# A change to a kernel

A Trainium2 kernel in raw Bass. Each change is traced through the code before it is run; then its result is given, and at the end why.

## The inputs

From the reference program:

~~~python
kernel_name = 'mk_vit_tower_d1_tok_img1024_r4_ce68cd'
~~~

The reference program's inputs, by name, type and shape:

~~~text
x: float32 [16, 256, 64, 2]
L0_tok_log_dt: float32 [256]
L0_tok_inv_A_real: float32 [256, 64]
L0_tok_A_imag: float32 [256, 64]
L0_tok_B_ri: float32 [256, 64, 2]
L0_attn_norm1_g: float32 [256]
L0_attn_norm1_b: float32 [256]
L0_attn_qkv_w: float32 [768, 256]
L0_attn_proj_w: float32 [256, 256]
L0_attn_proj_b: float32 [256]
L0_attn_norm2_g: float32 [256]
L0_attn_norm2_b: float32 [256]
L0_attn_fc1_w: float32 [1024, 256]
L0_attn_fc1_b: float32 [1024]
L0_attn_fc2_w: float32 [256, 1024]
L0_attn_fc2_b: float32 [256]
L0_ffn_Wq: float32 [256, 256]
L0_ffn_routers: float32 [255, 256]
L0_ffn_leaf_keys: float32 [256, 256]
L0_ffn_leaf_values: float32 [256, 256]
L0_ffn_Wout_w: float32 [256, 256]
L0_ffn_Wout_b: float32 [256]
~~~

## The kernel

This version passes the check below. Parts that the changes do not touch are left out, as marked.

~~~python
from contextlib import ExitStack
import concourse.bass as bass
from concourse import mybir
ALU = mybir.AluOpType
ACT = mybir.ActivationFunctionType
F32 = mybir.dt.float32
F32R = mybir.dt.float32r
P = 128
B, H, N, L = 16, 256, 64, 256
D = L
KD = D // P
HALVES = H // P
# ... lines 13 to 16 left out
CH = 16
SUB = 8
CHUNKS = H // CH
PAIRS = CHUNKS // 2
LOGS = 8
# ... lines 22 to 26 left out
TT = 4
GT = TT * P
GROUPS = B * H // GT
CQ = B // TT
LEVELS = 8
LEAVES = 256
DVE_U = 17
DVE_POWERS = DVE_U + 4 * (LOGS - 1)
DVE_TABLES = DVE_POWERS + 2 + 3 * 6 + 3
# ... lines 36 to 42 left out
CREDIT = 64
def vit_tower(nc, logdt, inv_ar, a_im, b_ri, c_ri, n1g, n1b, qkvT, projT, proj_b, n2g, n2b, fc1T, fc1_b,
              fc2T, fc2_b, wq, routersT, leafT, woutT, wout_b, consts, out):
    with ExitStack() as ctx:
# ... lines 47 to 51 left out
        cursor = [-(-nc.sbuf_base // 32) * 32]
        def sb(name, shape, dt=F32):
            t = nc.alloc_sbuf_tensor_at(name, shape, dt, offset=cursor[0])
            cursor[0] += size(shape)
            return t
# ... lines 57 to 60 left out
        def sem(name):
            s = ctx.enter_context(nc.semaphore(name))
            return s
        def lsem(name):
            s = sem(name)
            sems.append(s)
            return s
        h0 = sb("h0", [P, HALVES, B, D])
# ... lines 69 to 84 left out
        cursor[0] = prods_at
# ... lines 86 to 88 left out
        cursor[0] = shared
# ... lines 90 to 95 left out
        cursor[0] = weights_end
# ... lines 97 to 101 left out
        rest_at = cursor[0]
        cursor[0] = setup_at
# ... lines 104 to 111 left out
        cursor[0] = rest_at
# ... lines 113 to 115 left out
        craw = sb("craw", [P, 2, 2, CH, B])
        wt = sb("wt", [P, 2, CH, B])
        tokev = sb("tokev", [P, 2, CH // 4, P])
# ... lines 119 to 123 left out
        xh = sb("xh", [P, TT, D])
        bst1 = sb("bst1", [P, TT, 6])
        mv1 = sb("mv1", [P, TT, 2])
        pst1 = sb("pst1", [P, 7, TT])
        yh, yl = (sb(f"y{x}", [P, KD, GT], F32R) for x in "hl")
        qe = sb("qe", [P, KD, GT])
        qr = sb("qr", [P, KD, GT])
# ... lines 131 to 134 left out
        kvraw = sb("kvraw", [P, B, KD, P + 1])
        kvs = sb("kvs", [P, KD, P + 1])
        phase1_end = cursor[0]
        tab_at = cursor[0]
        cursor[0] = tab_at
        cursor[0] = phase1_end - size([P, KD, P + 1]) - size([P, B, KD, P + 1])
# ... lines 141 to 145 left out
        assert cursor[0] <= phase1_end
        cursor[0] = weights_end
        qf = sb("qf", [P, KD, TT, P])
        x1 = sb("x1", [P, TT, D])
        att = sb("att", [P, TT, D])
# ... lines 151 to 156 stand in the diff
        gf = sb("gf", [P, 2, GT])
        gh, gl = (sb(f"g{x}", [P, 2, GT], F32R) for x in "hl")
        r2 = sb("r2", [P, 2, TT, D])
# ... lines 160 to 162 left out
        x4Th, x4Tl = (sb(f"x4T{x}", [P, KD, GT], F32R) for x in "hl")
        th = sb("th", [P, TT, LEAVES])
        lpA = sb("lpA", [P, TT, LEAVES // 2])
        lpB = sb("lpB", [P, TT, LEAVES])
        lTh, lTl = (sb(f"lT{x}", [P, KD, GT], F32R) for x in "hl")
        outb = sb("outb", [P, TT, D])
        bst2 = sb("bst2", [P, TT, 6])
        mv2 = sb("mv2", [P, TT, 2])
        pst2 = sb("pst2", [P, 2, TT])
# ... lines 172 to 180 stand in the diff
            return PS[:, b, 0:w]
        h0s = nc.dram_tensor("h0_scratch", [H, B, 2, P], F32, kind="Internal").ap()
        qs = nc.dram_tensor("q_scratch", [KD, P, HALVES, B * P], F32, kind="Internal").ap()
        ld_tab, ld_qkv, ld_const, ld_w2 = sem("ld_tab"), sem("ld_qkv"), sem("ld_const"), sem("ld_w2")
        act_tab, dve_set, pool_set, pe_set = sem("act_tab"), sem("dve_set"), sem("pool_set"), sem("pe_set")
        act_set = sem("act_set")
        cld = [lsem(f"cld{i}") for i in range(2)]
        c2done = lsem("c2done")
        wdone = lsem("wdone")
        vdone = lsem("vdone")
# ... lines 191 to 197 stand in the diff
        qst = [lsem(f"qst{i}") for i in range(KD)]
        kvmm, kvact, kdone = lsem("kvmm"), lsem("kvact"), lsem("kdone")
        ksmm, ksum0, ksum1 = lsem("ksmm"), lsem("ksum0"), lsem("ksum1")
        qfd = lsem("qfd")
        attmm, attdone, attT, attTh, attTl = (lsem(x) for x in ("attmm", "attdone", "attT", "attTh", "attTl"))
        x1done, x1b = lsem("x1done"), lsem("x1b")
        prmm, x2done, v2done, xh2done = (lsem(x) for x in ("prmm", "x2done", "v2done", "xh2done"))
        x2T, x2Thd, x2Tld, r2done = (lsem(x) for x in ("x2T", "x2Thd", "x2Tld", "r2done"))
        f1mm, gact, gldone, f2mm = (lsem(x) for x in ("f1mm", "gact", "gldone", "f2mm"))
        h1done, v4done, x4done, o1done = (lsem(x) for x in ("h1done", "v4done", "x4done", "o1done"))
        x4T, x4Thd, x4Tld, gtmm = (lsem(x) for x in ("x4T", "x4Thd", "x4Tld", "gtmm"))
        thdone, tree, lT, lThd, lTld = (lsem(x) for x in ("thdone", "tree", "lT", "lThd", "lTld"))
        lvmm, outdone, outst = (lsem(x) for x in ("lvmm", "outdone", "outst"))
# ... lines 211 to 213 left out
        def three(pe, dst, ah, al, bh, bl, start, stop, **kw):
            pe.matmul(dst, ah, bh, start=start, stop=False, **kw)
            pe.matmul(dst, al, bh, start=False, stop=False, **kw)
            return pe.matmul(dst, ah, bl, start=False, stop=stop, **kw)
        @block.sync
        def _(sp):
            sp.dma_start(ldt[:, :], logdt.unsqueeze(0).to_broadcast([P, H])).then_inc(ld_tab, 16)
            for r in range(2):
                rows = slice(r * N, (r + 1) * N)
                sp.dma_start(iar[rows, :], inv_ar).then_inc(ld_tab, 16)
                sp.dma_start(aim[rows, :], a_im).then_inc(ld_tab, 16)
                sp.dma_start(btab[rows, 0, :], b_ri[r]).then_inc(ld_tab, 16)
                sp.dma_start(btab[rows, 1, :], b_ri[1 - r]).then_inc(ld_tab, 16)
            sp.dma_start(const[:, :], consts).then_inc(ld_const, 16)
            for n, v in enumerate((n1g, n1b, n2g, n2b)):
                sp.dma_start(nrm[:, n, :], v).then_inc(ld_const, 16)
            sp.dma_start(fc1bias[:, :], fc1_b).then_inc(ld_const, 16)
            sp.dma_start(qkvraw[:, :, :], qkvT.rearrange("(k p) o -> p k o", p=P)).then_inc(ld_qkv, 16)
            for s in sems:
                sp.sem_inc(s, CREDIT)
            def load_c(it, par):
                n = 2 * it + par
                sp.wait_ge(c2done, CREDIT + 2 * (n - 1))
                sp.dma_start(craw[:, par, 0, :, :], c_ri[:, :, bass.ds(n * CH, CH), :].rearrange(
                    "r n h c -> (r n) h c")).then_inc(cld[par], 16)
# ... lines 239 to 249 stand in the diff
                for cq in range(CQ):
# ... lines 251 to 274 stand in the diff
                             (leafraw, leafT), (woutraw, woutT)):
# ... lines 276 to 289 stand in the diff
                    sp.dma_start(qf[:, k, :, :].rearrange("p (h x) t -> p h (x t)", h=HALVES),
                                 qs[k, :, :, bass.ds(g * 2 * P, 2 * P)]).then_inc(qfd, 16)
            def store_out(g):
                sp.wait_ge(outdone, CREDIT + 2 * (g + 1))
# ... lines 294 to 304 stand in the diff
        @block.gpsimd
        def _(pool):
# ... lines 307 to 313 left out
            pool.wait_ge(dve_set, DVE_U)
            link(pool.tensor_copy(Er[:, :, 1], pw[:, 0, 0, :]))
            link(pool.tensor_copy(Ei[:, :, 1], pw[:, 0, 1, :]))
            for j, m in ((1, 2), (2, 4)):
                pool.wait_ge(dve_set, DVE_U + 4 * j)
                wr, wi = (pw[:, j, x, :].unsqueeze(2).to_broadcast([P, H, m]) for x in range(2))
# ... lines 320 to 326 left out
                link(pool.tensor_tensor(ei2, ei2, t, ALU.add))
            assert count[0] == POOL_TABLES, count[0]
            def rotate(it, par):
                n = 2 * it + par
                pool.wait_ge(c2done, CREDIT + 2 * (n + 1))
                ur, ui = (u128[:, x, bass.ds(n * CH, CH)].unsqueeze(2).to_broadcast([P, CH, B]) for x in range(2))
                one, two = (W[:, par, r, :, :, 0] for r in range(2))
                d1, d2 = (W[:, par, r, :, :, 1] for r in range(2))
                k = CREDIT + 6 * n
                pool.wait_ge(wdone, k)
                pool.wait_ge(tokmm, CREDIT + 2 * (n - 1))
                apart(pool)
                pool.tensor_tensor(d1, one, ur, ALU.mult).then_inc(wdone, 1)
                pool.tensor_tensor(wt[:, 0, :, :], two, ui, ALU.mult).then_inc(wdone, 1)
                pool.tensor_tensor(d2, two, ur, ALU.mult).then_inc(wdone, 1)
                pool.tensor_tensor(wt[:, 1, :, :], one, ui, ALU.mult).then_inc(wdone, 1)
                pool.wait_ge(wdone, k + 2)
                pool.tensor_tensor(d1, d1, wt[:, 0, :, :], ALU.add).then_inc(wdone, 1)
                pool.wait_ge(wdone, k + 4)
                pool.tensor_tensor(d2, d2, wt[:, 1, :, :], ALU.subtract).then_inc(wdone, 1)
            def scales(half, cq):
                u = half * CQ + cq
                pool.wait_ge(st1, CREDIT + 8 * (u + 1))
                pool.wait_ge(xh1, CREDIT + 6 * u)
                k = CREDIT + 7 * u
                v = mv1[:, :, 1]
                apart(pool)
                pool.tensor_scalar(pst1[:, 0, :], v, EPS, None, ALU.add).then_inc(r1done, 1)
                pool.wait_ge(r1done, k + 1)
                pool.tensor_tensor(pst1[:, 1, :], pst1[:, 0, :], halfpow[:, :], ALU.pow).then_inc(r1done, 1)
                pool.wait_ge(r1done, k + 2)
                pool.tensor_tensor(pst1[:, 2, :], v, pst1[:, 1, :], ALU.mult).then_inc(r1done, 1)
                pool.wait_ge(r1done, k + 3)
                pool.tensor_tensor(pst1[:, 3, :], pst1[:, 2, :], pst1[:, 1, :], ALU.mult).then_inc(r1done, 1)
                pool.wait_ge(r1done, k + 4)
                apart(pool)
                pool.tensor_scalar(pst1[:, 4, :], pst1[:, 3, :], EPS, None, ALU.add).then_inc(r1done, 1)
                pool.wait_ge(r1done, k + 5)
                pool.tensor_tensor(pst1[:, 5, :], pst1[:, 4, :], halfpow[:, :], ALU.pow).then_inc(r1done, 1)
                pool.wait_ge(r1done, k + 6)
                pool.tensor_tensor(pst1[:, 6, :], pst1[:, 5, :], pst1[:, 1, :], ALU.mult).then_inc(r1done, 1)
            pool.wait_ge(dve_set, DVE_POWERS)
# ... lines 369 to 381 stand in the diff
                pool.wait_ge(x1done, CREDIT + 4 * (g + 1))
                pool.tensor_tensor(x1[:, :, :], x1[:, :, :], rows(pbias), ALU.add).then_inc(x1b, 1)
            def rstd(g, stats, per, mv, pst, used, uses, done):
# ... lines 385 to 387 left out
                pool.tensor_scalar(pst[:, 0, :], mv[:, :, 1], EPS, None, ALU.add).then_inc(done, 1)
                pool.wait_ge(done, CREDIT + 2 * g + 1)
                pool.tensor_tensor(pst[:, 1, :], pst[:, 0, :], halfpow[:, :], ALU.pow).then_inc(done, 1)
            def residual(g):
                pool.wait_ge(h1done, CREDIT + 10 * (g - 1))
                r = r2[:, bass.ds(g % 2, 1), :, :].rearrange("p o t d -> p (o t) d")
                h = h0[:, :, bass.ds(2 * g, 2), :].rearrange("p h c d -> p h (c d)")
                x = x2[:, :, :].rearrange("p (h c) d -> p h (c d)", h=HALVES)
                r_ = r.rearrange("p (h c) d -> p h (c d)", h=HALVES)
                apart(pool)
                pool.tensor_tensor(r_, h, x, ALU.add).then_inc(r2done, 1)
                pool.wait_ge(r2done, CREDIT + 2 * g + 1)
                apart(pool)
                pool.tensor_tensor(r, r, rows(fc2bias), ALU.add).then_inc(r2done, 1)
            def out_bias(g):
                pool.wait_ge(h1done, CREDIT + 10 * (g + 1))
                pool.wait_ge(outdone, CREDIT + 2 * g)
                pool.tensor_tensor(o1[:, :, :], h1[:, :, :], rows(woutbias), ALU.add).then_inc(o1done, 1)
            def turn(it, a, m):
                if a:
                    add_proj_bias(it)
                    rstd(it, x2done, 10, mv2, pst2, xh2done, 4, v2done)
# ... lines 410 to 419 left out
        def _(act):
# ... lines 421 to 423 left out
            def operands(it, par):
                n = 2 * it + par
                act.wait_ge(cld[par], CREDIT + 48 * (it + 1))
                act.wait_ge(tokmm, CREDIT + 2 * (n - 1))
                act.activation(W[:, par, 0, :, :, 0], craw[:, par, 0, :, :], ACT.Copy).then_inc(c2done, 1)
                act.activation(W[:, par, 1, :, :, 0], craw[:, par, 1, :, :], ACT.Copy, scale=sgn[:, 0:1]).then_inc(
                    c2done, 1)
            def token_out(it, par):
                n = 2 * it + par
                act.wait_ge(tokmm, CREDIT + 2 * (n + 1))
                act.wait_ge(h0st[par], CREDIT + 16 * it)
                act.activation(tokev[:, par, :, :], bank(par), ACT.Copy).then_inc(tokout, 1)
            def y_high(half, cq):
                u = half * CQ + cq
                act.wait_ge(yT, CREDIT + u + 1)
                act.wait_ge(kvmm, CREDIT + TT * u)
                for k in range(KD):
                    act.activation(yh[:, k, :], bank(2 + k), ACT.Copy).then_inc(yhd, 1)
            def q_parts(half, cq):
                u = half * CQ + cq
                for o in range(KD):
                    act.wait_ge(qmm, CREDIT + KD * u + o + 1)
                    act.wait_ge(qst[o], CREDIT + 16 * u)
                    act.activation(qe[:, o, :], bank(4 + o), ACT.Exp, bias=qbias[:, o:o + 1]).then_inc(qact, 1)
                    act.activation(qr[:, o, :], bank(4 + o), ACT.Relu, bias=qbias[:, o:o + 1]).then_inc(qact, 1)
            def kv_parts(half, cq):
                u = half * CQ + cq
                for t in range(TT):
                    b = (6, 4, 5, 6)[t]
                    act.wait_ge(kvmm, CREDIT + TT * u + t + 1)
                    act.wait_ge(kdone, CREDIT + TT * u + t - 1)
                    act.wait_ge(ksmm, CREDIT + TT * u + t - 1)
                    act.activation(ke[:, t % 2, :], PS[:, b, 0:D], ACT.Exp).then_inc(kvact, 1)
# ... lines 457 to 486 stand in the diff
            act.activation(fc1h[:, :, :], fc1raw[:, :, :], ACT.Copy).then_inc(act_set, 1)
            act.activation(fc2h[:, :, :], fc2raw[:, :, :], ACT.Copy).then_inc(act_set, 1)
            act.activation(projh[:, :, :], projraw[:, :, :], ACT.Copy).then_inc(act_set, 1)
            act.wait_ge(pe_set, 5)
            for k in range(KD):
                act.activation(gateh[:, k, :], PS[:, 4 + k, 0:LEAVES], ACT.Copy).then_inc(act_set, 1)
# ... lines 493 to 498 stand in the diff
                for k in range(KD):
                    act.activation(dst(k), bank(b + k), ACT.Copy).then_inc(done, 1)
# ... lines 501 to 508 left out
            def turn(it, a, m, f):
# ... lines 510 to 515 left out
                if a:
                    high(lambda k: aTh[:, k, :], 4, attT, it, prmm, it, attTh)
# ... lines 518 to 521 left out
                if f:
                    act.wait_ge(gtmm, CREDIT + it - 1)
                    act.wait_ge(tree, CREDIT + 16 * (it - 2))
                    for b in range(2):
                        act.activation(th[:, 2 * b:2 * b + 2, :], bank(6 + b), ACT.Tanh, scale=0.5).then_inc(
                            thdone, 1)
                mlp(4)
                mlp(5)
                if a:
                    high(lambda k: x2Th[:, bass.ds(par, 1), k, :].rearrange("p o t -> p (o t)"), 4, x2T, it,
# ... lines 532 to 543 left out
        def _(dve):
            count = [0]
            def link(ins):
                count[0] += 1
                ins.then_inc(dve_set, 1)
                dve.wait_ge(dve_set, count[0])
# ... lines 550 to 567 left out
            link(dve.scalar_tensor_tensor(nr, zr, 1.0, omz, ALU.add, ALU.mult))
# ... lines 569 to 571 left out
            assert count[0] == DVE_U, count[0]
# ... lines 573 to 579 left out
            assert count[0] == DVE_POWERS, count[0]
            link(dve.tensor_scalar(X[:, :, 0], btab[:, 0, :], sgn[:, 1:2], None, ALU.mult))
            link(dve.tensor_scalar(Y[:, :, 0], btab[:, 1, :], -2.0, None, ALU.mult))
            for j, m in ((3, 1), (4, 2), (5, 4), (6, 8)):
                wr, wi = (pw[:, j, x, :].unsqueeze(2).to_broadcast([P, H, m]) for x in range(2))
# ... lines 585 to 587 left out
                tt(x_, x_, t, ALU.add)
# ... lines 589 to 593 left out
            assert count[0] == DVE_TABLES, count[0]
            def products(it, par):
                for s in range(2):
                    q = 2 * (2 * it + par) + s
                    dve.wait_ge(tokmm, CREDIT + q - 1)
                    x = X[:, bass.ds(q * SUB, SUB), :].unsqueeze(3).to_broadcast([P, SUB, NA, NE])
                    for r, e in enumerate((Er, Ei)):
# ... lines 601 to 622 stand in the diff
            def y_low(half, cq):
                u = half * CQ + cq
                dve.wait_ge(kvmm, CREDIT + TT * u)
                for k in range(KD):
                    dve.wait_ge(yhd, CREDIT + KD * u + k + 1)
                    dve.tensor_tensor(yl[:, k, :], bank(2 + k), yh[:, k, :].bitcast(F32),
                                      ALU.subtract).then_inc(yld, 1)
            def q_elu(half, cq):
                u = half * CQ + cq
                for o in range(KD):
                    dve.wait_ge(qact, CREDIT + 2 * (KD * u + o + 1))
                    dve.scalar_tensor_tensor(qe[:, o, :], qe[:, o, :], 1.0, qr[:, o, :], ALU.min,
                                             ALU.add).then_inc(qdone, 1)
            def k_elu(half, cq, t):
                n = TT * (half * CQ + cq) + t
                dve.wait_ge(kvact, CREDIT + 3 * n + 2)
                dve.wait_ge(ksmm, CREDIT + n - 1)
                dve.scalar_tensor_tensor(kt[:, t % 2, :], ke[:, t % 2, :], 1.0, kr[:, t % 2, :], ALU.min,
                                         ALU.add).then_inc(kdone, 1)
            def kv_sum(half, cq, t):
                n = TT * (half * CQ + cq) + t
                c = TT * cq + t
                raw = kvraw[:, bass.ds(c, 1), :, :].rearrange("p o k x -> p (o k) x")
# ... lines 646 to 651 left out
                dve.wait_ge(ksum1, k)
                dve.tensor_tensor(kvs[:, :, :], new, raw, ALU.add).then_inc(ksum1, 1)
                dve.wait_ge(ksum1, k + 1)
                m = kvm[:, bass.ds(c, 1), :, :].rearrange("p o k x -> p (o k) x")
                dve.tensor_tensor(m[:, :, 0:P], kvs[:, :, 0:P], mask.unsqueeze(1).to_broadcast([P, KD, P]),
# ... lines 657 to 665 stand in the diff
            dve.wait_ge(pool_set, POOL_TABLES)
            with dve.Fori(0, PAIRS // 2) as it:
                for par in range(2):
                    products(it, par)
            dve.wait_ge(ld_const, 16 * 6)
# ... lines 671 to 676 left out
            assert count[0] == DVE_BCOL
# ... lines 678 to 680 left out
            assert count[0] == DVE_QKV
            dve.wait_ge(act_set, 4)
            tt(qkvl[:, :, :], qkvraw[:, :, :], qkvh[:, :, :].bitcast(F32), ALU.subtract)
# ... lines 684 to 704 stand in the diff
            dve.wait_ge(pe_set, 3)
            tt(fc1bias[:, :], fc1bias[:, :], PS[:, 0, 0:JH], ALU.add)
            for k in range(KD):
                link(dve.tensor_scalar(fc1raw[:, k, :], fc1raw[:, k, :], nrm[:, 2, k:k + 1], None, ALU.mult))
            assert count[0] == DVE_FC1
# ... lines 710 to 715 left out
                tt(gatel[:, k, :], PS[:, 4 + k, 0:LEAVES], gateh[:, k, :].bitcast(F32), ALU.subtract)
            for k in range(KD):
# ... lines 718 to 723 stand in the diff
                dve.wait_ge(attmm, CREDIT + g + 1)
                k = CREDIT + 7 * g
                dve.wait_ge(attdone, k)
                for b in range(3):
                    n = min(3, TT * KD - 3 * b)
                    r = PS[:, 4 + b, 0:n * QW].rearrange("p (r x) -> p r x", x=QW)
                    dve.tensor_scalar(zden[:, 3 * b:3 * b + n, :], r[:, :, P:QW], EPS_ATTN, None,
                                      ALU.add).then_inc(attdone, 1)
# ... lines 732 to 736 left out
                for b in range(3):
                    n = min(3, TT * KD - 3 * b)
                    r = PS[:, 4 + b, 0:n * QW].rearrange("p (r x) -> p r x", x=QW)
                    dve.tensor_tensor(regions[:, 3 * b:3 * b + n, :].rearrange("p r (h e) -> p r h e", h=HPB),
                                      r[:, :, 0:P].rearrange("p r (h e) -> p r h e", h=HPB),
                                      zrec[:, 3 * b:3 * b + n, :].unsqueeze(3).to_broadcast([P, n, HPB, HD]),
                                      ALU.mult).then_inc(attdone, 1)
            def remake_x1(g):
                dve.wait_ge(x2done, CREDIT + 10 * g)
                for t in range(TT):
                    m, r = (mr[:, x, t // 2, bass.ds(2 * g + t % 2, 1)] for x in range(2))
                    dve.tensor_scalar(x1[:, t, :], one_tile(g, t), m, r, ALU.subtract, ALU.mult).then_inc(
                        x1done, 1)
            def low(dst, high, b, used, uses, hdone, g, done):
                dve.wait_ge(used, CREDIT + uses)
                for k in range(KD):
                    dve.wait_ge(hdone, CREDIT + KD * g + k + 1)
                    dve.tensor_tensor(dst(k), bank(b + k), high(k).bitcast(F32), ALU.subtract).then_inc(done, 1)
            def stats(x, bst, mv, done, k):
                dve.wait_ge(done, k)
                for t in range(TT):
                    dve.bn_stats(bst[:, t, :], x[:, t, :]).then_inc(done, 1)
# ... lines 759 to 762 left out
            def residual2(g):
# ... lines 764 to 766 left out
                dve.wait_ge(xh2done, CREDIT + 4 * g)
                for b in range(2):
                    dve.tensor_tensor(x2[:, 2 * b:2 * b + 2, :], PS[:, 4 + b, :].rearrange("p (t d) -> p t d", t=2),
                                      x1[:, 2 * b:2 * b + 2, :], ALU.add).then_inc(x2done, 1)
                stats(x2, bst2, mv2, x2done, CREDIT + 10 * g + 2)
            def normalize(dst, x, mv, pst, g, stats_, scale, used, uses, done):
                dve.wait_ge(stats_, CREDIT + 10 * (g + 1))
                dve.wait_ge(scale, CREDIT + 2 * (g + 1))
                dve.wait_ge(used, CREDIT + uses)
                for t in range(TT):
                    dve.tensor_scalar(dst[:, t, :], x[:, t, :], mv[:, t, 0:1], pst[:, 1, t:t + 1],
                                      ALU.subtract, ALU.mult).then_inc(done, 1)
            def gelu_low(g, j):
                n = JH * g + j
                dve.wait_ge(gact, CREDIT + 2 * (n + 1))
# ... lines 782 to 795 stand in the diff
                    nodes = src[:, :, 0:n]
                    dve.wait_ge(tree, k + 2 * level)
                    dve.scalar_tensor_tensor(pairs[:, :, :, 1], th[:, :, n - 1:2 * n - 1], 1.0, nodes,
                                             ALU.add, ALU.mult).then_inc(tree, 1)
                    dve.wait_ge(tree, k + 2 * level + 1)
                    dve.scalar_tensor_tensor(pairs[:, :, :, 0], nodes, 2.0, pairs[:, :, :, 1],
                                             ALU.mult, ALU.subtract).then_inc(tree, 1)
            def finish(g):
# ... lines 804 to 806 left out
                for b in range(2):
                    dve.tensor_tensor(outb[:, 2 * b:2 * b + 2, :],
                                      PS[:, 6 + b, :].rearrange("p (t d) -> p t d", t=2),
                                      o1[:, 2 * b:2 * b + 2, :], ALU.add).then_inc(outdone, 1)
            def after_mlp(g):
# ... lines 812 to 815 left out
                r = r2[:, bass.ds(g % 2, 1), :, :].rearrange("p o t d -> p (o t) d")
                for b in range(2):
                    dve.tensor_tensor(h1[:, 2 * b:2 * b + 2, :], PS[:, 2 + b, :].rearrange("p (t d) -> p t d", t=2),
                                      r[:, 2 * b:2 * b + 2, :], ALU.add).then_inc(h1done, 1)
                stats(h1, bst4, mv4, h1done, CREDIT + 10 * g + 2)
            def turn(it, a, m, f):
                buf = bass.ds(it % 2, 1)
# ... lines 823 to 833 left out
                if f:
                    low(lambda k: x4Tl[:, k, :], lambda k: x4Th[:, k, :], 6, gtmm, it - 2, x4Thd, it - 2, x4Tld)
# ... lines 836 to 847 stand in the diff
                        4, f1mm, JH * (it - 1), x2Thd, it, x2Tld)
                mlp(6)
# ... lines 850 to 854 left out
                if m:
                    after_mlp(it - 1)
                    normalize(x4, h1, mv4, pst4, it - 1, h1done, v4done, x4T, it - 1, x4done)
            turn(0, True, False, False)
            turn(1, True, True, False)
            with dve.Fori(2, GROUPS) as it:
                turn(it, True, True, True)
            turn(GROUPS, False, True, True)
            turn(GROUPS + 1, False, False, True)
        @block.tensor
        def _(pe):
            def tokens(it, par):
# ... lines 867 to 869 left out
                pe.wait_ge(tokout, CREDIT + n - 1)
                for s in range(2):
                    pe.wait_ge(vdone, CREDIT + 2 * (2 * n + s + 1))
                    for i in range(SUB):
                        h = s * SUB + i
                        rows = slice(32 * (h % 4), 32 * (h % 4) + 32)
                        dst = PS[rows, par, (h // 4) * P:(h // 4 + 1) * P]
                        for r in range(2):
                            w = W[:, par, r, h, :, :].rearrange("p c b -> p (c b)")
                            mm = pe.matmul(dst, w, prods[:, s, r, i, :], start=r == 0, stop=r == 1)
                    mm.then_inc(tokmm, 1)
            def transposes(src, b, done):
# ... lines 882 to 885 left out
            def y_transposes(half, cq):
                u = half * CQ + cq
                pe.wait_ge(xh1, CREDIT + 6 * u + 4)
                pe.wait_ge(yld, CREDIT + KD * u)
                transposes(xh, 2, yT)
            def q_products(half, cq):
                u = half * CQ + cq
                pe.wait_ge(yld, CREDIT + KD * (u + 1))
                pe.wait_ge(yhd, CREDIT + KD * (u + 1))
                for o in range(KD):
                    pe.wait_ge(kvact, CREDIT + 3 * (TT * (u - 1) + 2 + o))
                    for k in range(KD):
                        w = slice(o * P, (o + 1) * P)
                        mm = three(pe, bank(4 + o), qkvh[:, k, w], qkvl[:, k, w], yh[:, k, :], yl[:, k, :],
                                   k == 0, k == KD - 1)
                    mm.then_inc(qmm, 1)
            def kv_products(half, cq, t):
                u = half * CQ + cq
                if t in (0, 3):
                    pe.wait_ge(kvact, CREDIT + 3 * (TT * u + (1 if t else 0)))
                else:
                    pe.wait_ge(qact, CREDIT + 2 * (KD * u + t))
                b = (6, 4, 5, 6)[t]
                pe.matmul(bank(b), onesr[:, :], kvb[:, :], start=True, stop=False)
                for k in range(KD):
                    x = slice(t * P, (t + 1) * P)
                    mm = three(pe, bank(b), yh[:, k, x], yl[:, k, x], qkvh[:, k, D:3 * D], qkvl[:, k, D:3 * D],
                               False, k == KD - 1)
                mm.then_inc(kvmm, 1)
            def kv_sums(half, cq, t):
                n = TT * (half * CQ + cq) + t
                c = TT * cq + t
                pe.wait_ge(kdone, CREDIT + n + 1)
                pe.wait_ge(kvact, CREDIT + 3 * (n + 1))
                if half == 0:
                    pe.wait_ge(ksum0, CREDIT + c)
                else:
                    pe.wait_ge(ksum1, CREDIT + 3 * c)
                for k in range(KD):
# ... lines 925 to 933 stand in the diff
                    kv_sums(half, cq, t)
            with pe.Fori(0, PAIRS // 2) as it:
                for par in range(2):
                    tokens(it, par)
            pe.wait_ge(dve_set, DVE_BCOL)
# ... lines 939 to 944 left out
                    mm = pe.matmul(PS[:, 7, o:o + 1], qkvraw[:, k, o * P:(o + 1) * P], nrm[:, 1, k:k + 1],
                                   start=k == 0, stop=k == KD - 1)
# ... lines 947 to 961 stand in the diff
                for k in range(KD):
                    mm = pe.matmul(PS[:, 0, j:j + 1], fc1raw[:, k, j * P:(j + 1) * P], nrm[:, 3, k:k + 1],
# ... lines 964 to 971 stand in the diff
                                   start=k == 0, stop=k == KD - 1)
            mm.then_inc(pe_set, 1)
            for o in range(KD):
                for k in range(KD):
# ... lines 976 to 985 stand in the diff
                    for k in range(KD):
                        r = t * KD + k
                        kv = kvm[:, bass.ds(2 * g + t % 2, 1), k, :].rearrange("p o x -> p (o x)")
# ... lines 989 to 998 left out
            def fc1(g, j):
# ... lines 1000 to 1005 left out
                buf = bass.ds(g % 2, 1)
# ... lines 1007 to 1022 left out
            def turn(it, a, m, f):
# ... lines 1024 to 1058 left out
                if a:
                    pe.wait_ge(xh2done, CREDIT + 4 * (it + 1))
# ... lines 1061 to 1064 left out
                if f:
                    pe.wait_ge(tree, CREDIT + 16 * (it - 1))
# ... lines 1067 to 1126 left out
~~~

## The check

Each version is built for the chip and then run in the instruction-level simulator with its race detector on. The run must end, and the outputs must be finite and agree with the reference within bounds. A version can fail by a data race, a semaphore race, a deadlock, NaN or inf, wrong values, a read of memory that it has not written, or a refusal by the build. The simulator fills memory that was never written with NaN and refuses most reads of bytes that still belong to an earlier tile.

## Change 1, to the kernel above

~~~diff
--- before.py
+++ after.py
@@ -151,6 +151,10 @@
         zden = sb("zden", [P, TT * KD, HPB])
         zrec = sb("zrec", [P, TT * KD, HPB])
         aTh, aTl = (sb(f"aT{x}", [P, KD, GT], F32R) for x in "hl")
+        pbias = sb("pbias", [P, D])
+        fc2bias = sb("fc2bias", [P, D])
+        woutbias = sb("woutbias", [P, D])
+        assert cursor[0] <= rest_at
         x2 = sb("x2", [P, TT, D])
         xh2 = att
         x2Th, x2Tl = (sb(f"x2T{x}", [P, 2, KD, GT], F32R) for x in "hl")
@@ -172,9 +176,6 @@
         bst4 = sb("bst4", [P, TT, 6])
         mv4 = sb("mv4", [P, TT, 2])
         pst4 = sb("pst4", [P, 2, TT])
-        pbias = sb("pbias", [P, D])
-        fc2bias = sb("fc2bias", [P, D])
-        woutbias = sb("woutbias", [P, D])
         assert max(cursor[0], phase1_end) <= nc.sbuf_usable_end, (cursor[0], phase1_end)
         PS = ps("PS", [P, 8, 512])
         def bank(b, w=512):
@@ -191,7 +192,7 @@
         tokmm = lsem("tokmm")
         tokout = lsem("tokout")
         h0st = [lsem(f"h0st{i}") for i in range(2)]
-        h0ld = sem("h0ld")
+        h0ld, ld_bias = sem("h0ld"), sem("ld_bias")
         st1, r1done, xh1 = lsem("st1"), lsem("r1done"), lsem("xh1")
         yT, yhd, yld = lsem("yT"), lsem("yhd"), lsem("yld")
         qmm, qact, qdone = lsem("qmm"), lsem("qact"), lsem("qdone")
@@ -239,11 +240,6 @@
                 for r in range(2):
                     sp.dma_start(craw[r * N:(r + 1) * N, par, 1, :, :],
                                  c_ri[1 - r, :, bass.ds(n * CH, CH), :]).then_inc(cld[par], 16)
-            def store_h0(it, par):
-                n = 2 * it + par
-                sp.wait_ge(tokout, CREDIT + n + 1)
-                sp.dma_start(h0s[bass.ds(n * CH, CH)].rearrange("(g f) c b a -> (f c b) g a", f=4),
-                             tokev[:, par, :, :]).then_inc(h0st[par], 16)
             def load_h0(half):
                 for par in range(2):
                     sp.wait_ge(h0st[par], CREDIT + 16 * (PAIRS // 2) * (half + 1))
@@ -251,24 +247,9 @@
                     sp.dma_start(h0[:, half, cq * TT:(cq + 1) * TT, :],
                                  h0s[half * P:(half + 1) * P, cq * TT:(cq + 1) * TT].rearrange(
                                      "h c b a -> h c (b a)")).then_inc(h0ld, 16)
-            def store_q(half, cq):
-                u = half * CQ + cq
-                for k in range(KD):
-                    sp.wait_ge(qdone, CREDIT + KD * u + k + 1)
-                    sp.dma_start(qs[k, :, half, bass.ds(cq * GT, GT)], qe[:, k, :]).then_inc(qst[k], 16)
-            with sp.Fori(0, PAIRS // 2) as it:
+            with sp.Fori(0, PAIRS // 2 + 1) as it:
                 for par in range(2):
                     load_c(it, par)
-                for par in range(2):
-                    store_h0(it, par)
-            load_h0(0)
-            with sp.Fori(PAIRS // 2, PAIRS) as it:
-                for par in range(2):
-                    load_c(it, par)
-                for par in range(2):
-                    store_h0(it, par)
-                store_q(0, it - PAIRS // 2)
-            load_h0(1)
             sp.wait_ge(dve_set, DVE_ALL)
             sp.wait_ge(pe_set, 2)
             for dst, src in ((fc1raw, fc1T), (fc2raw, fc2T), (projraw, projT), (wqraw, wq),
@@ -276,14 +257,15 @@
                 sp.dma_start(dst[:, :, :], src.rearrange("(k p) o -> p k o", p=P)).then_inc(ld_w2, 16)
             sp.dma_start(routraw[:, :, 0:LEAVES - 1], routersT.rearrange("(k p) o -> p k o", p=P)).then_inc(
                 ld_w2, 16)
-            with sp.Fori(0, CQ) as cq:
-                store_q(1, cq)
+            load_h0(0)
+            with sp.Fori(PAIRS // 2 + 1, PAIRS) as it:
+                for par in range(2):
+                    load_c(it, par)
+            load_h0(1)
             sp.wait_ge(dve_set, DVE_W2)
             sp.wait_ge(act_set, 11)
             for dst, src in ((pbias, proj_b), (fc2bias, fc2_b), (woutbias, wout_b)):
-                sp.dma_start(dst[:, :], src.unsqueeze(0).to_broadcast([P, D])).then_inc(ld_const, 16)
-            for k in range(KD):
-                sp.wait_ge(qst[k], CREDIT + 16 * GROUPS)
+                sp.dma_start(dst[:, :], src.unsqueeze(0).to_broadcast([P, D])).then_inc(ld_bias, 16)
             def load_q(g):
                 sp.wait_ge(attmm, CREDIT + g)
                 for k in range(KD):
@@ -294,11 +276,17 @@
                 for half in range(HALVES):
                     sp.dma_start(out[bass.ds(2 * g, 2), half * P:(half + 1) * P, :].rearrange("c p d -> p c d"),
                                  outb[:, 2 * half:2 * half + 2, :]).then_inc(outst, 16)
+            for k in range(KD):
+                sp.wait_ge(qst[k], CREDIT + 16 * (CQ + 1))
             load_q(0)
             load_q(1)
-            with sp.Fori(2, GROUPS) as g:
-                load_q(g)
+            for k in range(KD):
+                sp.wait_ge(qst[k], CREDIT + 16 * GROUPS)
+            load_q(2)
+            with sp.Fori(2, GROUPS - 1) as g:
+                load_q(g + 1)
                 store_out(g - 2)
+            store_out(GROUPS - 3)
             store_out(GROUPS - 2)
             store_out(GROUPS - 1)
             sp.wait_ge(outst, CREDIT + 32 * GROUPS)
@@ -369,13 +357,18 @@
             with pool.Fori(0, PAIRS // 2) as it:
                 for par in range(2):
                     rotate(it, par)
-            with pool.Fori(PAIRS // 2, PAIRS) as it:
-                for par in range(2):
-                    rotate(it, par)
-                scales(0, it - PAIRS // 2)
+            scales(0, 0)
+            with pool.Fori(PAIRS // 2, PAIRS - 1) as it:
+                rotate(it, 0)
+                scales(0, it - PAIRS // 2 + 1)
+                rotate(it, 1)
+            for par in range(2):
+                rotate(PAIRS - 1, par)
             with pool.Fori(0, CQ) as cq:
                 scales(1, cq)
-            pool.wait_ge(ld_const, 16 * 9)
+            pool.wait_ge(ld_bias, 16 * 3)
+            for k in range(KD):
+                pool.wait_ge(qst[k], CREDIT + 16 * GROUPS)
             def rows(bias):
                 return bias[:, :].unsqueeze(1).to_broadcast([P, TT, D])
             def add_proj_bias(g):
@@ -457,30 +450,47 @@
                     act.activation(kr[:, t % 2, :], PS[:, b, 0:D], ACT.Relu).then_inc(kvact, 1)
                     act.activation(vt[:, t % 2, :, 0:P], PS[:, b, D:2 * D].rearrange("p (k c) -> p k c", k=KD),
                                    ACT.Copy).then_inc(kvact, 1)
-            act.wait_ge(dve_set, DVE_TABLES)
+            def store_h0(it, par):
+                n = 2 * it + par
+                act.wait_ge(tokout, CREDIT + n + 1)
+                act.dma_start(h0s[bass.ds(n * CH, CH)].rearrange("(g f) c b a -> (f c b) g a", f=4),
+                              tokev[:, par, :, :]).then_inc(h0st[par], 16)
+            def store_q(half, cq):
+                u = half * CQ + cq
+                for k in range(KD):
+                    act.wait_ge(qdone, CREDIT + KD * u + k + 1)
+                    act.dma_start(qs[k, :, half, bass.ds(cq * GT, GT)], qe[:, k, :]).then_inc(qst[k], 16)
+            act.wait_ge(dve_set, DVE_POWERS)
+            operands(0, 0)
             with act.Fori(0, PAIRS // 2) as it:
-                for par in range(2):
-                    operands(it, par)
-                for par in range(2):
-                    token_out(it, par)
+                operands(it, 1)
+                token_out(it, 0)
+                store_h0(it, 0)
+                operands(it + 1, 0)
+                token_out(it, 1)
+                store_h0(it, 1)
             act.wait_ge(dve_set, DVE_QKV)
             act.activation(qkvh[:, :, :], qkvraw[:, :, :], ACT.Copy).then_inc(act_set, 1)
             act.activation(kvbh[:, :], PS[0:N, 6, :], ACT.Copy).then_inc(act_set, 1)
             act.activation(kvb[0:32, :], PS[0:32, 6, :], ACT.Copy).then_inc(act_set, 1)
             act.activation(qbias[:, :], PS[:, 7, 0:KD], ACT.Copy).then_inc(act_set, 1)
             act.wait_ge(act_set, 4)
-            with act.Fori(PAIRS // 2, PAIRS) as it:
-                for par in range(2):
-                    operands(it, par)
+            def both(it, more):
+                cq = it - PAIRS // 2
+                operands(it, 1)
+                y_high(0, cq)
                 token_out(it, 0)
-                y_high(0, it - PAIRS // 2)
+                store_h0(it, 0)
+                if more:
+                    operands(it + 1, 0)
+                q_parts(0, cq)
                 token_out(it, 1)
-                q_parts(0, it - PAIRS // 2)
-                kv_parts(0, it - PAIRS // 2)
-            with act.Fori(0, CQ) as cq:
-                y_high(1, cq)
-                q_parts(1, cq)
-                kv_parts(1, cq)
+                store_h0(it, 1)
+                store_q(0, cq)
+                kv_parts(0, cq)
+            with act.Fori(PAIRS // 2, PAIRS - 1) as it:
+                both(it, True)
+            both(PAIRS - 1, False)
             act.wait_ge(dve_set, DVE_FC1)
             act.wait_ge(tokmm, CREDIT + 2 * CHUNKS)
             act.wait_ge(vdone, CREDIT + 4 * CHUNKS)
@@ -493,6 +503,13 @@
             for k in range(KD):
                 act.activation(leafh[:, k, :], PS[:, 6 + k, 0:D], ACT.Copy, scale=2.0 ** -LEVELS).then_inc(
                     act_set, 1)
+            with act.Fori(0, CQ) as cq:
+                y_high(1, cq)
+                q_parts(1, cq)
+                store_q(1, cq)
+                kv_parts(1, cq)
+            for k in range(KD):
+                act.wait_ge(qst[k], CREDIT + 16 * GROUPS)
             def high(dst, b, made, g, used, uses, done):
                 act.wait_ge(made, CREDIT + g + 1)
                 act.wait_ge(used, CREDIT + uses)
@@ -601,22 +618,24 @@
                         w = e[:, bass.ds(q * SUB, SUB), :].unsqueeze(2).to_broadcast([P, SUB, NA, NE])
                         dve.tensor_tensor(prods[:, s, r, :, :].rearrange("p h (a e) -> p h a e", a=NA), x, w,
                                           ALU.mult).then_inc(vdone, 1)
-            def norm1(half, cq):
+            def tile(half, cq, t):
+                return h0[:, half, bass.ds(cq * TT + t, 1), :].rearrange("p o d -> p (o d)")
+            def norm1_stats(half, cq):
                 u = half * CQ + cq
-                def tile(t):
-                    return h0[:, half, bass.ds(cq * TT + t, 1), :].rearrange("p o d -> p (o d)")
                 dve.wait_ge(xh1, CREDIT + 6 * u)
                 for t in range(TT):
-                    dve.bn_stats(bst1[:, t, :], tile(t)).then_inc(st1, 1)
+                    dve.bn_stats(bst1[:, t, :], tile(half, cq, t)).then_inc(st1, 1)
                 dve.wait_ge(st1, CREDIT + 8 * u + TT)
                 apart(dve)
                 for t in range(TT):
                     dve.bn_aggr(mv1[:, t, :], bst1[:, t, :]).then_inc(st1, 1)
+            def norm1_apply(half, cq):
+                u = half * CQ + cq
                 dve.wait_ge(st1, CREDIT + 8 * (u + 1))
                 dve.wait_ge(r1done, CREDIT + 7 * (u + 1))
                 dve.wait_ge(yT, CREDIT + u)
                 for t in range(TT):
-                    dve.tensor_scalar(xh[:, t, :], tile(t), mv1[:, t, 0:1], pst1[:, 6, t:t + 1],
+                    dve.tensor_scalar(xh[:, t, :], tile(half, cq, t), mv1[:, t, 0:1], pst1[:, 6, t:t + 1],
                                       ALU.subtract, ALU.mult).then_inc(xh1, 1)
                 dve.tensor_copy(mr[:, 0, half, bass.ds(cq * TT, TT)], mv1[:, :, 0]).then_inc(xh1, 1)
                 dve.tensor_copy(mr[:, 1, half, bass.ds(cq * TT, TT)], pst1[:, 1, :]).then_inc(xh1, 1)
@@ -657,9 +676,11 @@
                                   ALU.mult).then_inc(ksum1, 1)
                 dve.tensor_tensor(m[:, :, P:QW], kvs[:, :, P:P + 1].to_broadcast([P, KD, HPB]),
                                   mask8.unsqueeze(1).to_broadcast([P, KD, HPB]), ALU.mult).then_inc(ksum1, 1)
-            def keys(half, cq):
+            def keys(half, cq, more):
                 for t in range(TT):
                     k_elu(half, cq, t)
+                    if t == 0 and more:
+                        norm1_apply(half, cq + 1)
                     if t:
                         kv_sum(half, cq, t - 1)
                 kv_sum(half, cq, TT - 1)
@@ -684,21 +705,21 @@
             tt(kvb[32:N, :], PS[32:N, 6, :], kvbh[32:N, :].bitcast(F32), ALU.subtract)
             assert count[0] == DVE_ALL
             dve.wait_ge(h0ld, 16 * CQ)
-            with dve.Fori(PAIRS // 2, PAIRS) as it:
+            norm1_stats(0, 0)
+            norm1_apply(0, 0)
+            def both(it, more):
                 cq = it - PAIRS // 2
                 products(it, 0)
-                norm1(0, cq)
+                y_low(0, cq)
+                if more:
+                    norm1_stats(0, cq + 1)
+                q_elu(0, cq)
                 products(it, 1)
-                y_low(0, cq)
-                q_elu(0, cq)
-                keys(0, cq)
+                keys(0, cq, more)
+            with dve.Fori(PAIRS // 2, PAIRS - 1) as it:
+                both(it, True)
+            both(PAIRS - 1, False)
             dve.wait_ge(ksum0, CREDIT + B)
-            dve.wait_ge(h0ld, 2 * 16 * CQ)
-            with dve.Fori(0, CQ) as cq:
-                norm1(1, cq)
-                y_low(1, cq)
-                q_elu(1, cq)
-                keys(1, cq)
             dve.wait_ge(ld_w2, 16 * 7)
             link(dve.memset(routraw[:, :, LEAVES - 1:LEAVES], 0.0))
             assert count[0] == DVE_ROUT
@@ -718,6 +739,20 @@
                 link(dve.scalar_tensor_tensor(leafl[:, k, :], PS[:, 6 + k, 0:D], 2.0 ** -LEVELS,
                                               leafh[:, k, :].bitcast(F32), ALU.mult, ALU.subtract))
             assert count[0] == DVE_W2, count[0]
+            dve.wait_ge(h0ld, 2 * 16 * CQ)
+            norm1_stats(1, 0)
+            norm1_apply(1, 0)
+            def second(cq, more):
+                y_low(1, cq)
+                if more:
+                    norm1_stats(1, cq + 1)
+                q_elu(1, cq)
+                keys(1, cq, more)
+            with dve.Fori(0, CQ - 1) as cq:
+                second(cq, True)
+            second(CQ - 1, False)
+            for k in range(KD):
+                dve.wait_ge(qst[k], CREDIT + 16 * GROUPS)
             def one_tile(g, t):
                 return h0[:, t // 2, bass.ds(2 * g + t % 2, 1), :].rearrange("p o d -> p (o d)")
             def attention(g):
@@ -782,14 +817,16 @@
                 dve.wait_ge(f2mm, CREDIT + n - 1)
                 dve.tensor_tensor(gl[:, j % 2, :], gf[:, j % 2, :], gh[:, j % 2, :].bitcast(F32),
                                   ALU.subtract).then_inc(gldone, 1)
-            def leaf_probabilities(g):
+            def leaf_probabilities(g, first, last):
                 k = CREDIT + 16 * g
-                dve.wait_ge(tree, k)
-                dve.wait_ge(thdone, CREDIT + 2 * (g + 1))
-                dve.wait_ge(lT, CREDIT + g)
-                dve.tensor_scalar(lpA[:, :, 1:2], th[:, :, 0:1], 1.0, None, ALU.add).then_inc(tree, 1)
-                dve.tensor_scalar(lpA[:, :, 0:1], th[:, :, 0:1], -1.0, 1.0, ALU.mult, ALU.add).then_inc(tree, 1)
-                for level in range(1, LEVELS):
+                if first == 0:
+                    dve.wait_ge(tree, k)
+                    dve.wait_ge(thdone, CREDIT + 2 * (g + 1))
+                    dve.wait_ge(lT, CREDIT + g)
+                    dve.tensor_scalar(lpA[:, :, 1:2], th[:, :, 0:1], 1.0, None, ALU.add).then_inc(tree, 1)
+                    dve.tensor_scalar(lpA[:, :, 0:1], th[:, :, 0:1], -1.0, 1.0, ALU.mult, ALU.add).then_inc(
+                        tree, 1)
+                for level in range(max(first, 1), last):
                     n = 2 ** level
                     src, dst = ((lpA, lpB), (lpB, lpA))[level % 2 == 0]
                     pairs = dst[:, :, 0:2 * n].rearrange("p t (n s) -> p t n s", s=2)
@@ -836,12 +873,13 @@
                 mlp(3)
                 if a:
                     residual2(it)
+                    normalize(xh2, x2, mv2, pst2, it, x2done, v2done, attT, it + 1, xh2done)
                 mlp(4)
                 if f:
-                    leaf_probabilities(it - 2)
-                if a:
-                    normalize(xh2, x2, mv2, pst2, it, x2done, v2done, attT, it + 1, xh2done)
+                    leaf_probabilities(it - 2, 0, 6)
                 mlp(5)
+                if f:
+                    leaf_probabilities(it - 2, 6, LEVELS)
                 if a:
                     low(lambda k: x2Tl[:, buf, k, :].rearrange("p o t -> p (o t)"),
                         lambda k: x2Th[:, buf, k, :].rearrange("p o t -> p (o t)"),
@@ -925,9 +963,9 @@
                     mm = pe.matmul(PS[:, 7, k * (P + 1):(k + 1) * (P + 1)], kt[:, t % 2, k * P:(k + 1) * P],
                                    vt[:, t % 2, k, :], start=True, stop=True)
                 mm.then_inc(ksmm, 1)
-            def group(half, cq):
-                q_products(half, cq)
-                kv_products(half, cq, 0)
+            def keys(half, cq, more):
+                if more:
+                    y_transposes(half, cq + 1)
                 for t in range(TT):
                     if t + 1 < TT:
                         kv_products(half, cq, t + 1)
@@ -947,15 +985,18 @@
             mm.then_inc(pe_set, 1)
             pe.wait_ge(dve_set, DVE_ALL)
             pe.wait_ge(act_set, 4)
-            with pe.Fori(PAIRS // 2, PAIRS) as it:
+            def both(it, more):
+                cq = it - PAIRS // 2
                 tokens(it, 0)
-                y_transposes(0, it - PAIRS // 2)
+                q_products(0, cq)
+                kv_products(0, cq, 0)
                 tokens(it, 1)
-                group(0, it - PAIRS // 2)
+                keys(0, cq, more)
+            y_transposes(0, 0)
+            with pe.Fori(PAIRS // 2, PAIRS - 1) as it:
+                both(it, True)
+            both(PAIRS - 1, False)
             pe.wait_ge(ksum0, CREDIT + B)
-            with pe.Fori(0, CQ) as cq:
-                y_transposes(1, cq)
-                group(1, cq)
             pe.wait_ge(ld_w2, 16 * 7)
             pe.wait_ge(tokout, CREDIT + CHUNKS)
             for j in range(JH):
@@ -964,8 +1005,7 @@
                                    start=k == 0, stop=k == KD - 1)
             mm.then_inc(pe_set, 1)
             pe.wait_ge(dve_set, DVE_ROUT)
-            pe.wait_ge(kvact, CREDIT + 3 * TT * GROUPS)
-            pe.wait_ge(ksum1, CREDIT + 3 * B)
+            pe.wait_ge(kvact, CREDIT + 3 * TT * CQ)
             for o in range(KD):
                 for k in range(KD):
                     mm = pe.matmul(PS[:, 4 + o, 0:LEAVES], wqraw[:, k, o * P:(o + 1) * P], routraw[:, k, :],
@@ -976,10 +1016,20 @@
                     mm = pe.matmul(PS[:, 6 + o, 0:D], leafraw[:, k, o * P:(o + 1) * P], woutraw[:, k, :],
                                    start=k == 0, stop=k == KD - 1)
             mm.then_inc(pe_set, 1)
+            def second(cq, more):
+                q_products(1, cq)
+                kv_products(1, cq, 0)
+                keys(1, cq, more)
+            y_transposes(1, 0)
+            with pe.Fori(0, CQ - 1) as cq:
+                second(cq, True)
+            second(CQ - 1, False)
             pe.wait_ge(dve_set, DVE_W2)
             pe.wait_ge(act_set, 11)
             def attention(g):
                 pe.wait_ge(qfd, CREDIT + 32 * (g + 1))
+                if type(g) is int and g == 0:
+                    pe.wait_ge(ksum1, CREDIT + 3 * B)
                 pe.wait_ge(x2Tld, CREDIT + KD * g)
                 pe.wait_ge(outdone, CREDIT + 2 * (g - 2))
                 for t in range(TT):
~~~

### Trace

1. Hunks in order.
- SBUF: `pbias`, `fc2bias`, `woutbias` move between `aTh/aTl` and `x2`, with `assert cursor[0] <= rest_at`.
- `ld_bias` is added.
- SP loses `store_h0`/`store_q`. It runs five `load_c` pairs, then the W2 loads, `load_h0(0)`, `load_c` for 5..7, `load_h0(1)`, the biases, and an early `load_q(0)`. `load_q` runs one group further ahead of `store_out`.
- Pool: `scales` is pipelined by one group, with new waits on `ld_bias` and `qst`.
- ACT: starts at `DVE_POWERS`, `operands` runs one chunk ahead, it issues both stores, and half 1 follows the weight splits.
- DVE: `norm1` is split into stats/apply and pipelined; half 1 follows `DVE_W2`; `normalize(xh2)` moves earlier; `leaf_probabilities` is split at level 6.
- PE: `y_transposes` moves one group ahead; half 1 follows the gate/leaf products; the `ksum1` wait moves into `attention(0)`.

2. Constants: CHUNKS=16, PAIRS=8, CQ=4, GROUPS=8, TT=4, KD=2. Below, counts leave out CREDIT.

3. First loop. `load_c` for n=8 needs `c2done` 14 and n=9 needs 16. ACT does n=0, then (1,2),(3,4),(5,6),(7,8). `operands(4,0)` needs `cld[0]` 48*5, supplied by SP's fifth trip, and `tokmm` 14. n=7 gives `c2done` 16, so n=9 loads too. No cycle.

4. Can ACT start too early at `DVE_POWERS`? The operand read besides `craw` is `sgn[:, 0:1]`. DVE itself reads `sgn[:,1:2]` immediately after `assert count[0] == DVE_POWERS`, so `sgn` is likely ready by then. `craw` is guarded by `cld`. Whether `W` shares bytes with a table temporary depends on left-out lines.

5. Half 0 entry. SP needs `DVE_ALL` and `pe_set` 2, both reached before DVE's `h0ld` wait, and then issues `load_h0(0)` after `h0st[par]` 64. ACT stored n=0..7 in its first loop. Could two stores share `h0st`? `token_out(it)` waits `h0st[par]` 16*it before rewriting `tokev`, so one store per semaphore is in flight.

6. Trip it=4, cq=0. DVE has done stats and apply of u=0, and Pool `scales(0,0)`. PE `y_transposes(0,0)` gets `xh1` 4. Pool `rotate(4,0)` needs `c2done` 18: n=0..8 gives 18. ACT `operands(4,1)` needs `tokmm` 16, met. `y_high` gets `yT` 1. DVE `products(4,0)`, then `y_low` gets `yhd` 2, then `norm1_stats(0,1)` needs `xh1` 6, present. PE `tokens(4,0)`, `q_products`, `kv_products(0)` proceed. ACT `operands(5,0)` needs `tokmm` 18 and `cld[0]` 288; SP's second loop supplies the load after `c2done` 18.

7. Is there a cycle around `tokens(4,1)`? It needs `products(4,1)`, which follows `q_elu(0)`, which needs `qact` 4. `q_parts(0)` precedes `token_out(4,1)` on ACT, so it is reached. `rotate(4,1)` follows `scales(0,1)`, which needs `st1` 16 from the stats already done. Then `store_q` needs `qdone`, met by `q_elu`.

8. Inside `keys`, PE waits for `xh1` 10. DVE reaches `norm1_apply(0,1)` after `k_elu(0)`, which needs `kvact` 2 from `kv_parts` t=0, and PE issued that product before `keys`. Closed. Banks 2 and 3 are free at `yld` 2. For u=1, `q_products` on bank 4 waits `kvact` 6 (t=1 evacuated) and bank 5 waits 9.

9. Middle and last: it=6 does `operands(7,0)`, stats/apply u=3 and `scales(0,3)`; `both(7,False)` adds none. Pool ends with `rotate(7,0)`, `rotate(7,1)`. All sixteen chunks and four scales are counted. SP's last load n=15 needs `c2done` 28, met.

10. W2 loads now overlap half 0. The old order had every token stored first, through `load_h0(1)`. Do the raw weights touch live tables? The old loads ran beside half 1, so they were kept clear of its live buffers such as `kvraw` and `qe`. Against `X`, `Er`, `W`, `prods` and `u128` the addresses are in left-out lines. The waits on `DVE_ALL` and `pe_set` 2 cover `qkvraw`'s readers and the finished setup tables. No printed line shows an overlap.

11. Weights between halves. PE reuses banks 4 to 6 after `kvact` 3*TT*CQ = 48, and bank 7 after `ksum0` B. Does `second` overwrite gate/leaf results in banks 4..7? `q_products(1,0)` waits `yld` 10; `y_low(1,0)` follows every DVE link up to `DVE_W2`, and those use `gateh`/`leafh` from ACT. The `yhd` wait also comes from ACT work queued behind its own copies. The Trainium skill (the PSUM page) asks for guarding by bank, and this chain does so.

12. `scales(1,0)` follows the rotations and needs `st1` 40, given after `h0ld` 128. `load_h0(1)` needs only the stores. PE `second(3,False)` ends with `kv_sums`, which waits for all `kvact`, so `attention(0)` may reuse banks 4..6. `turn(0, ...)` passes an int, so the `ksum1` 48 wait exists before `kvm` is read; later groups share PE's queue.

13. Bias writes. SP waits `DVE_W2` and `act_set` 11, and the bias loads behind these waits run while half 1 runs. The assert keeps the biases below `rest_at`, where `craw`, `xh`, `yh`, `qe` and `kvraw` start. Nothing printed of half 1 but `h0`, which is placed first, lives below, though the home of `qkvh` is left out. The total footprint is unchanged: 3 KiB moved. Pool waits `ld_bias` 48; DVE's earlier `ld_const` 96 stays exact.

14. Early `load_q(0)`: `qst[k]` 16*5 means u=0..4. Group 0 needs columns 0..255 of both halves, written at u=0 and u=4 (columns 0..511). The Trainium skill (the DMA page) warns that two transfers in flight on one semaphore can fill each other's count. `q_parts(u)` waits `qst[o]` 16*u before rewriting `qe`, so store u+1 is not issued before store u has landed. `load_q(1)` waits for `attention(0)`; groups 2 and up follow the full count. ACT, DVE and Pool wait for all `qst` before phase 2 overwrites `qe`.

15. SP loop: g=2 issues `load_q(3)`, needing `attmm` 3, before `store_out(0)`. PE `attention(2)` needs `outdone` 0; in general `attention(g)` needs groups up to g-3 finished, and `store_out(g-3)` was issued one trip earlier. The last trip, g=6, loads 7 and stores 4; 5, 6, 7 follow. Complete.

16. Leaf split: levels 1..5, then 6 and 7; `k + 2*level` and the `lpA`/`lpB` parity stay continuous, 16 increments. Could PE wait for `tree` before feeding `mlp(5)`? DVE's slice 5 needs fc1 of j=5, and PE's wait `tree` 16*(it-1) stands after lines 1061 to 1064, left out. ACT runs `mlp(4)`, `mlp(5)` before the x2 high copy, which fits PE issuing them first, but the order is not printed. The earlier `normalize` depends on `x2done`, `v2done` and `attT`, none of which needs slice 4.

17. Weighing: no printed line gives a fault. The riskiest new access is the early `load_q(0)` from `q_scratch`, closed by `act.wait_ge(qst[o], CREDIT + 16 * u)` together with the CQ+1 count. The remaining risk is unprinted address overlap and PE's place for the tree wait. A pass is expected.

Verdict before the run: it passes the check (chance of passing: 77 in 100).

### Result

The version passed the check.

## Why change 1 passed

A near version failed with a data race:

~~~text
RaceCondition: Single-core race (core 0)
WRITE(o1_134) without proper synchronization with prior op READ(qe_102) that updates qst0 to 192, but this WRITE only waited on qst0 >= 176. The prior op is SDMA packets on HWDGE queue of Activation (qActDynamicHW) engines 0,1,2,3,4,5,6,7,8,9,10,11,12,13,14,15 (#30 on engine 0).
[cut]
~~~

From that version to this one:

~~~diff
--- before.py
+++ after.py
@@ -368,4 +368,6 @@
                 scales(1, cq)
             pool.wait_ge(ld_bias, 16 * 3)
+            for k in range(KD):
+                pool.wait_ge(qst[k], CREDIT + 16 * GROUPS)
             def rows(bias):
                 return bias[:, :].unsqueeze(1).to_broadcast([P, TT, D])
@@ -507,4 +509,6 @@
                 store_q(1, cq)
                 kv_parts(1, cq)
+            for k in range(KD):
+                act.wait_ge(qst[k], CREDIT + 16 * GROUPS)
             def high(dst, b, made, g, used, uses, done):
                 act.wait_ge(made, CREDIT + g + 1)
@@ -748,4 +752,6 @@
                 second(cq, True)
             second(CQ - 1, False)
+            for k in range(KD):
+                dve.wait_ge(qst[k], CREDIT + 16 * GROUPS)
             def one_tile(g, t):
                 return h0[:, t // 2, bass.ds(2 * g + t % 2, 1), :].rearrange("p o d -> p (o d)")
~~~

The change lets phase 2 start early. `load_q(0)` and `load_q(1)` go out after `CREDIT + 16 * (CQ + 1)` instead of the full count, and the stores that read `qe` now sit on ACT's queue. The easiest break is a phase-2 tensor written over `qe` while the last store still reads it.

In the near version that happened. With CREDIT 64 and GROUPS 8, the last store brings qst0 to 64 + 128 = 192. The write of `o1` is covered only to 176 = 64 + 16 * 7, likely the wait in `q_parts` for u = 7. `o1` is written by Pool in `out_bias`. SP's full wait stands before `load_q(2)`, too late for group 0's `o1`. In the kernel before the change SP waited for the full count ahead of `load_q(0)`, so all of phase 2 followed it.

Here Pool waits for `qst[k]` at `CREDIT + 16 * GROUPS` before phase 2 (hunk 1), which closes the reported pair. Hunks 2 and 3 do the same for ACT and DVE; dropping either alone is not run.

The rule comes from the message and from the Trainium skill's DMA page: only the full completion count shows that a DMA has finished with its bytes.

On a chip. No chip run of this version is shown, and a pass in the simulator leaves that open.

The trace in hindsight. Step 14 decided it: it checked the early load against qst at 16*5 and noted that ACT, DVE and Pool all wait for every `qst` "before phase 2 overwrites `qe`", which is the protection the near version lacked. Step 17 named the early load as riskiest; the near run broke on the `o1` write over `qe`. Steps 4, 10, 13 and 16 rested partly on left-out lines: the addresses of `W`, the weight buffers and `qkvh`, and PE's place for the `tree` wait. The pass settles these for the simulator only.

To carry over. When a phase's first load is allowed to start before all earlier DMA stores have landed, check for each engine that writes in the new phase that it waits for the full completion count of stores still reading buffers whose bytes it reuses.
